# A change to a kernel

A Trainium2 kernel in raw Bass for eight cores. Each change is traced through the code before it is run; then its result is given, and at the end why.

## The inputs

From the reference program:

~~~python
kernel_name = 'mk_decoder_postln_d2_seqx_r4_b2f7f0'
~~~

The reference program's inputs, by name, type and shape, before any split over the cores:

~~~text
x: float32 [2, 1024, 256]
ctx_1024: float32 [2, 77, 256]
fside_1x16xSxS2_0: float32 [1, 16, 1024, 77]
mask_Bx1xSxS2_ik1: int32 [2, 1, 1024, 77]
L0_attn_gamma_h: float32 [256]
L0_attn_wq_h: float32 [256, 512]
L0_attn_wkv_h: float32 [256, 1024]
L0_attn_wo_h: float32 [512, 256]
L0_attn_ln_g: float32 [256]
L0_attn_ln_b: float32 [256]
L0_attn_wqkv_l: float32 [256, 1536]
L0_attn_wo_l: float32 [512, 256]
L0_attn_rt_q: float32 [256]
L0_attn_rt_kv: float32 [256]
L0_xattn_Wq: float32 [256, 256]
L0_xattn_bq: float32 [256]
L0_xattn_Wk: float32 [256, 256]
L0_xattn_bk: float32 [256]
L0_xattn_Wv: float32 [256, 256]
L0_xattn_bv: float32 [256]
L0_xattn_Wo: float32 [256, 256]
L0_ffn_fast_b: float32 [16, 16]
L0_ffn_w_fc: float32 [1024, 256]
L0_ffn_w_proj: float32 [256, 1024]
L0_ffn_u: float32 [1024, 16]
L0_ffn_v: float32 [16, 256]
L0_ffn_gate: float32 []
L1_attn_qkv_w: float32 [768, 256]
L1_attn_temperature: float32 [16, 1, 1]
L1_attn_proj_w: float32 [256, 256]
L1_attn_proj_b: float32 [256]
L1_xattn_w_out: float32 [256, 256]
L1_ffn_v_first: float32 [4, 512, 256]
L1_ffn_capital_shares: float32 [3]
L1_ffn_ln1_w: float32 [256]
L1_ffn_ln1_b: float32 [256]
L1_ffn_ln2_w: float32 [256]
L1_ffn_ln2_b: float32 [256]
L1_ffn_Wr: float32 [256, 256]
L1_ffn_Wv: float32 [256, 256]
L1_ffn_Wo: float32 [256, 256]
L1_ffn_Ws: float32 [256, 256]
L1_ffn_K_rwkv: float32 [2, 256, 1024]
L1_ffn_V_rwkv: float32 [2, 1024, 256]
L1_ffn_conf_rwkv: float32 [2, 256]
L1_ffn_W1: float32 [256, 256]
L1_ffn_W2: float32 [256, 256]
L1_ffn_W3: float32 [256, 256]
L1_ffn_conf_trans: float32 [256]
L1_ffn_w_diff: float32 [256]
L1_ffn_W_aff: float32 [256, 3]
L1_ffn_W_bridge: float32 [256, 256]
~~~

## The kernel

This version passes the check below. Parts that the changes do not touch are left out, as marked.

~~~python
from contextlib import ExitStack
import concourse.bass as bass
from concourse import mybir
F32 = mybir.dt.float32
FR = mybir.dt.float32r
BF16 = mybir.dt.bfloat16
I32 = mybir.dt.int32
ALU = mybir.AluOpType
ACT = mybir.ActivationFunctionType
AXX = mybir.AxisListType.X
P = 128
B, N, D = 2, 1024, 256
T = N // P
U = T // 2
DC = D // P
NC = 512
NH = N // NC
CORES = 8
CPB = CORES // B
NO = N // CPB
TO = NO // P
# ... lines 22 to 26 left out
KEYS = 256
H, DK = 16, 16
WIN = 64
S2 = 77
HG = 4
HID = 1024
HT = HID // P
# ... lines 34 to 44 left out
EXPERT = ("Wr", "Wv", "Wo", "Ws", "W1", "W2", "W3")
NEG = -1.0e30
EPS = 1.0e-5
FIRST_CONSTS = 4
# ... lines 49 to 54 stand in the diff
    def bank(self, k):
        return self.banks[k % len(self.banks)]
def decoder(nc, a, out):
    ctx = ExitStack()
    with ctx:
        def sb(name, cols, dt=F32, parts=P):
# ... lines 61 to 63 left out
        X = sb("X", [T, D])
        with ExitStack() as space:
            OHT = space.enter_context(nc.sbuf_tensor("OHT", [P, NSEL // P, N], FR))
        XN = sb("XN", [T, D])
        XT = sb("XT", [2, DC, NP], FR)
        XO = sb("XO", [TO, D])
        XOT = sb("XOT", [DC, NO])
# ... lines 71 to 78 left out
        ident = sb("ident", [P])
# ... lines 80 to 88 left out
        cols = sb("cols", [32])
# ... lines 90 to 94 left out
        nhalf = sb("nhalf", [32])
        warmed = sb("warmed", [3])
        st = sb("st", [T, 6])
        mv = sb("mv", [T, 2])
        ve = sb("ve", [T])
        rstd = sb("rstd", [T])
# ... lines 101 to 111 left out
        lg = sb("lg", [TO, 8])
        bids = sb("bids", [TO, 3])
        win = sb("win", [TO, 3])
        cc = sb("cc", [TO, 3])
        dd = sb("dd", [TO, 3])
        def overlay(name, off, cols):
            with ExitStack() as space:
                if off:
                    space.enter_context(nc.sbuf_tensor(f"before_{name}", [P, off], F32))
                return space.enter_context(nc.sbuf_tensor(name, [P] + list(cols), FR))
# ... lines 122 to 130 left out
        wqkvP = overlay("wqkvP", 7168, [2, DC, 3 * 512])
        W2P = overlay("W2P", 22016, [HT, D])
        W1P = overlay("W1P", 24064, [DC, HID])
        uW = overlay("uW", 18944, [HT, LRK])
        uS = overlay("uS", 19712, [HID])
# ... lines 136 to 143 stand in the diff
        xoS = overlay("xoS", 28672, [2, DC, NO])
        wkv1P = overlay("wkv1P", 24576, [2, DC, 2 * D])
        R = sb("R", [34816])
        def r(off, *dims, parts=P):
            n = 1
            for d in dims:
                n *= d
            v = R[0:parts, off:off + n]
            if len(dims) == 2:
                return v.rearrange("p (a b) -> p a b", a=dims[0])
            if len(dims) == 3:
                return v.rearrange("p (a b c) -> p a b c", a=dims[0], b=dims[1])
            if len(dims) == 4:
                return v.rearrange("p (a b c d) -> p a b c d", a=dims[0], b=dims[1], c=dims[2])
            return v
# ... lines 159 to 196 left out
        KT = r(0, HG, N)
        QT = r(4096, HG, NO)
        KQ = XN[:].rearrange("p t d -> p (t d)").rearrange("p (s h c) -> p s h c", s=4, h=H)
        V32 = r(16384, T, H, 32)
        Pb = r(20480, PB_SLOTS, 2, 2, NO)
        OTp = r(26624, HG, NO)
        OS = r(28672, NO)
        RC = r(29184, NO)
# ... lines 205 to 207 left out
        kblk1 = r(10656, DC, 8, S2)
        vpad1 = r(30208, H, 32, parts=S2)
# ... lines 210 to 222 stand in the diff
        ST = r(10240, DC, NO)
        TT = r(11264, DC, NO)
        SS2 = r(33792, DC, NO)
        hx = r(30720, 4, NC)
        sqx = r(32768, 2, NC)
        krwH = XT[:].rearrange("p i c n -> p (i c n)")[:, 0:2 * DC * HID].rearrange("p (x c n) -> p x c n", x=2, c=DC)
        PS = ctx.enter_context(nc.psum_tensor("PS", [P, 8, 512], F32))
# ... lines 230 to 232 left out
        A = ring("act_bank", [bk[i] for i in (0, 1, 2, 3)])
        V = ring("dve_bank", [bk[i] for i in (4, 5, 6, 7)])
# ... lines 235 to 241 left out
        R1 = ring("den_bank", [bk[7]])
        PJ = ring("proj_bank", [PS[:, 4:6, 0:D]])
# ... lines 244 to 253 left out
        ld_krw, ld_vrw = sem("ld_krw"), sem("ld_vrw")
        krw_high, krw_split = sem("krw_high"), sem("krw_split")
        vrw_high, vrw_split = sem("vrw_high"), sem("vrw_split")
        xos_high, xos_split = sem("xos_high"), sem("xos_split")
        st_out = sem("st_out")
# ... lines 259 to 282 left out
        ve_ready = sem("ve_ready")
        rstd_ready = sem("rstd_ready")
        xn_ready = sem("xn_ready")
# ... lines 286 to 299 left out
        sq_ready = sem("sq_ready")
# ... lines 301 to 303 left out
        ot_ready = sem("ot_ready")
# ... lines 305 to 309 left out
        lg_ready = sem("lg_ready")
        conf_ready = sem("conf_ready")
        x2_ready = sem("x2_ready")
        own_ready = sem("own_ready")
        tt_ready = sem("tt_ready")
# ... lines 315 to 318 left out
        marks = {}
# ... lines 320 to 336 left out
            def job(self, q):
                return self.n.get(q.name, 0)
            def bank(self, q):
                return q.bank(self.job(q) - 1)
            def take(self, q):
                self.n[q.name] = self.job(q) + 1
                return self.job(q)
            def claim(self, q):
                self.n[q.name] = self.job(q) + 1
                return self.job(q) > len(q.banks)
            def space(self, q):
                return self.job(q) - len(q.banks)
            def total(self, q, k=None):
                return self.job(q) if k is None else k
# ... lines 351 to 353 left out
        def _(pe):
# ... lines 355 to 358 left out
            def accumulate(dst, pairs, first=True, last=True):
                for i, (lhsT, rhs) in enumerate(pairs):
                    ins = mm(dst, lhsT, rhs, start=(first and i == 0), stop=(last and i == len(pairs) - 1))
                return ins
            def split3(wide, moving):
                return [(wide(0), moving(0)), (wide(0), moving(1)), (wide(1), moving(0))]
            def spin(n, s):
                for _ in range(n):
                    mm(s, zeros[:, 0:P], zeros[:], start=True, stop=True)
            def turn(u, src, q=V, spins=0):
# ... lines 369 to 373 left out
                pe.wait_ge(xn_ready, xn[0])
                for c in range(DC):
                    for j in range(2):
                        ins = pe.transpose(s[:, 256 * c + P * j:256 * c + P * j + P],
                                           src[:, 2 * u + j, P * c:P * c + P], ident[:])
                ins.then_inc(q.full, 1)
# ... lines 380 to 396 stand in the diff
                return XT[:, i, c, PAD + P * t:PAD + P * t + P]
            def xh(i, c, n):
                return XT[:, i, c, PAD + NC * n:PAD + NC * n + NC]
            def project(w, rhs):
                return [pair for c in range(DC) for pair in split3(lambda i: w(i, c), lambda i: rhs(i, c))]
            def mark(name, q):
                marks.setdefault(name, []).append(g.job(q))
            def routes(k):
                for n in range(NH):
                    if g.claim(V):
                        pe.wait_ge(V.free, g.space(V))
                    accumulate(g.bank(V), [(rtb[:, k, c], xT0[:, c, NC * n:NC * n + NC]) for c in range(DC)]).then_inc(V.full, 1)
# ... lines 409 to 425 left out
            for n in range(NH):
                pe.wait_ge(xt_ready, U // NH * (n + 1))
# ... lines 428 to 495 left out
            def scores(k):
# ... lines 497 to 500 left out
                for j in range(2):
# ... lines 502 to 507 left out
                    for w in range(2):
                        q = P * i + WIN * w
                        lo = WIN if (i, w) == (0, 0) else WIN * w
                        hi = KEYS - WIN if (i, w) == (T - 1, 1) else WIN * w + 3 * WIN
# ... lines 512 to 758 left out
            def split_T(i):
# ... lines 760 to 768 left out
                src = KQ[:, i % 2 if i < T else 2 + i - T].rearrange("p h c -> p (h c)")
# ... lines 770 to 804 left out
            def self_scores(i):
                hg, kt = i // (T // 2), 2 * (i % (T // 2))
# ... lines 807 to 818 left out
            def self_out(i):
                hg, kt = i // (T // 2), 2 * (i % (T // 2))
# ... lines 821 to 831 left out
            def spread(i):
                pe.wait_ge(O1.free, g.total(O1, i + 1))
                if g.claim(R1):
# ... lines 835 to 846 stand in the diff
                if i < groups:
                    self_scores(i)
# ... lines 849 to 852 left out
            assert 2 * groups % len(S1.banks) == 2
            g.claim(PJ)
            pe.wait_ge(S1.free, 2 * groups - 2)
            project_groups(0, 1)
            spread(HG - 1)
# ... lines 858 to 868 stand in the diff
                            pe.wait_ge(V.free, g.space(V))
                        s = g.bank(V)
                        mm(s[:, 0:4 * S2], xo(m, t), kblk1[:, m, 4 * hh:4 * hh + 4].rearrange("p h k -> p (h k)"),
# ... lines 872 to 908 left out
            turn_sums(0)
            cross_probs(1, 1)
# ... lines 911 to 924 stand in the diff
                if g.claim(q):
                    pe.wait_ge(q.free, g.space(q))
                s = g.bank(q)
                if spins:
                    spin(spins, s)
                    pe.wait_ge(A.free, turned_own)
                for m in range(DC):
                    ins = accumulate(s[:, NO * m:NO * m + NO], [(w7[:, w, c, P * m:P * m + P], src(c)) for c in range(DC)])
# ... lines 933 to 939 stand in the diff
            wide(V, Wv, own)
            if g.claim(A):
                pe.wait_ge(A.free, g.space(A))
# ... lines 943 to 965 stand in the diff
            ins.then_inc(V.full, 1)
            wide(V, W1, own)
            pe.wait_ge(krw_split, 1)
            pe.wait_ge(xos_split, 1)
            for x in range(2):
                for i in range(HT // 2):
# ... lines 972 to 974 left out
                    for j in range(2):
                        m = 2 * i + j
                        ins = accumulate(s[:, NO * j:NO * j + NO], project(
# ... lines 978 to 994 stand in the diff
            s = g.bank(V)
# ... lines 996 to 1002 stand in the diff
        def _(sp):
            g = Eng(sp)
            for u in range(U):
                sp.dma_start(X[:, 2 * u:2 * u + 2], a["x"][256 * u:256 * u + 256, :].rearrange("(t p) d -> p t d", p=P)).then_inc(ld_x[u], 16)
            sp.dma_start(xT0, a["xT"].rearrange("(c p) n -> p c n", p=P)).then_inc(ld_xT, 16)
            for j in range(3):
                cut_j = slice(512 * j, 512 * j + 512)
                sp.dma_start(wqkv[:, :, cut_j], a["wqkv_l"][:, cut_j].rearrange("(c p) n -> p c n", p=P)).then_inc(ld_wqkv[j], 16)
            sp.dma_start(ctxT[:], a["ctxT"].rearrange("(c p) n -> p c n", p=P)).then_inc(ld_ctx, 16)
            sp.dma_start(ctxV[:], a["ctx"]).then_inc(ld_ctx, 16)
# ... lines 1013 to 1023 left out
            ):
                sp.dma_start(dst, src).then_inc(ld_once, 16)
            sp.dma_start(W1T, a["w_fcT"].rearrange("(c p) n -> p c n", p=P)).then_inc(ld_fc, 16)
            sp.dma_start(W2T, a["w_projT"].rearrange("(c p) n -> p c n", p=P)).then_inc(ld_proj, 16)
            sp.wait_ge(SR.full, 2 * T)
            for dst, src in ((lr_v, a["v"]), (lr_u, a["uT"]), (lr_fb, a["fbT"])):
                sp.dma_start(dst, src).then_inc(ld_low, 16)
            sp.wait_ge(V.full, g.total(V, marks["l0"][0]))
            sp.dma_start(maskI, a["maskT"]).then_inc(ld_mask, 16)
            sp.wait_ge(SO.full, NH * DC)
            sp.dma_start(wqkv1, a["qkv1T"].rearrange("(c p) n -> p c n", p=P)).then_inc(ld_wqkv1, 16)
            sp.wait_ge(projp_zero, 1)
            for h in range(H):
                sp.dma_start(projp[32 * (h % HG):32 * (h % HG) + DK, h // HG], a["projT"][DK * h:DK * h + DK, :]).then_inc(ld_w1, 16)
            sp.dma_start(projp[DK:DK + 1, 0], a["proj_b"]).then_inc(ld_w1, 16)
            sp.wait_ge(V.full, g.total(V, marks["qk"][-1]))
# ... lines 1040 to 1056 stand in the diff
            def seq(ins):
                steps[0] += 1
                ins.then_inc(const_ready, 1)
# ... lines 1060 to 1064 left out
            seq(pool.memset(nhalf[:], -0.5))
            seq(pool.memset(ident[:], 0.0))
            sel(ident[:], ALU.not_equal, 1.0, 0, [[-1, P]], 1)
# ... lines 1068 to 1079 stand in the diff
                    seq(pool.memset(upto[:], -1.0))
                if u == 1:
                    sel(upto[:], ALU.is_ge, 0.0, 0, [[-1, P]], 1)
            assert steps[0] == MASK_CONSTS, steps[0]
            for j in range(3):
                pool.wait_ge(wqkv_high, j + 1)
                cut_j = slice(512 * j, 512 * j + 512)
                pool.tensor_tensor(wqkvP[:, 1, :, cut_j], wqkv[:, :, cut_j], wqkvP[:, 0, :, cut_j].bitcast(F32), ALU.subtract).then_inc(wqkv_split, 1)
# ... lines 1088 to 1105 left out
            pool.tensor_tensor(rn0[:], ss0[:], nhalf[:, 0:T], ALU.pow).then_inc(rn0_ready, 1)
# ... lines 1107 to 1113 left out
            pool.tensor_tensor(xw0[:, 1], xw[:, 0], xw0[:, 0].bitcast(F32), ALU.subtract).then_inc(xw0_split, 1)
            for k in range(WD):
                pool.wait_ge(rs_ready, (k + 1))
                i, h = k // 2, 4 * (k % 2)
                pool.tensor_tensor(E[:, i % 2, h:h + 4], E[:, i % 2, h:h + 4],
                                         rs[:, i % 2, h:h + 4].unsqueeze(2).to_broadcast([P, 4, KEYS]), ALU.mult).then_inc(e_norm, 1)
# ... lines 1120 to 1125 left out
                if 4 <= k < 6:
                    for p in (2 * k - 8, 2 * k - 7):
                        pool.wait_ge(wo_high, p + 1)
                        pool.tensor_tensor(woP[:, 1, p], wo_l[:, p], woP[:, 0, p].bitcast(F32), ALU.subtract).then_inc(wo_split, 1)
                if k % 2 == 1 and 0 <= k // 2 - 1 < T:
                    i = k // 2 - 1
                    pool.wait_ge(OR.free, i + 1)
                    pool.tensor_tensor(oTL[:, :, P * i:P * i + P], oTs, oTH[:, :, P * i:P * i + P].bitcast(F32), ALU.subtract).then_inc(ot_low, 1)
# ... lines 1134 to 1138 left out
            pool.tensor_copy(kbP[:, 0, :, :, 0:S2], kblk0[:]).then_inc(w_step, 1)
            pool.wait_ge(w_step, 2)
            pool.tensor_tensor(kbP[:, 1, :, :, 0:S2], kblk0[:], kbP[:, 0, :, :, 0:S2].bitcast(F32), ALU.subtract).then_inc(kb_split, 1)
# ... lines 1142 to 1150 left out
            for i in range(T + 1):
# ... lines 1152 to 1155 left out
                pool.tensor_tensor(rqk[:, cols_i], rqk[:, cols_i], nhalf[:, cols_i], ALU.pow).then_inc(rqk_ready, 1)
# ... lines 1157 to 1160 left out
                pool.tensor_copy(vpad1.rearrange("p (i e) c -> p i e c", e=2)[:, :, e, DK * e:DK * e + DK],
                                 ctxV[:].rearrange("p (i e d) -> p i e d", e=2, d=DK)[:, :, e]).then_inc(kv1_ready, 1)
# ... lines 1163 to 1193 stand in the diff
                act.activation(XT[:, 0, :, PAD + 256 * u:PAD + 256 * u + 256], xy[:, u % 2], ACT.Copy).then_inc(xhi_ready, 1)
            def evac_T(u):
                k = turned[0]
                turned[0] += 1
                job = marks["turn"][U + k]
                act.wait_ge(V.full, job)
                act.activation(XT[:, 0, :, PAD + 256 * u:PAD + 256 * u + 256],
                               V.bank(job - 1).rearrange("p (c n) -> p c n", c=DC), ACT.Copy).then_inc(xth_ready, 1)
            def square(t):
                act.activation(junkq[:, t], X[:, t], ACT.Square, accum_out=ss0[:, t:t + 1]).then_inc(ss_ready, 1)
            def route_rows(k):
                if k:
                    act.wait_ge(V.free, g.total(V, marks["scol"][0]))
                for n in range(NH):
                    job = marks["srow"][k] - NH + 1 + n
                    act.wait_ge(V.full, job)
                    act.activation(Srow[:, k, NC * n:NC * n + NC], V.bank(job - 1), ACT.Copy).then_inc(V.free, 1)
            def weights_high(j):
                act.wait_ge(ld_wqkv[j], 16)
                act.activation(wqkvP[:, 0, :, 512 * j:512 * j + 512], wqkv[:, :, 512 * j:512 * j + 512], ACT.Copy).then_inc(wqkv_high, 1)
# ... lines 1214 to 1269 left out
            def window_exp(k):
# ... lines 1271 to 1276 left out
                for j in range(2):
                    for e in range(2):
                        x = h + 2 * j + e
                        ins = act.activation(E[:, i % 2, x], s[:, e, j], ACT.Exp,
                                             bias=nm[:, i % 2, x:x + 1], accum_out=sm[:, i % 2, x:x + 1])
# ... lines 1282 to 1308 left out
            for n in range(NH):
                if n == 1:
                    act.activation(warmed[:, 0:1], ones[:, 0:1], ACT.Silu)
                for m in range(DC):
# ... lines 1313 to 1317 left out
                    act.activation(qH[:, m, NC * n:NC * n + NC], V.bank(job - 1), ACT.Identity,
                                   bias=cols[:, 6 + m:7 + m]).then_inc(qh_ready, 1)
# ... lines 1320 to 1364 left out
            def split_evac(i):
                act.wait_ge(A.full, g.take(A))
                s = g.bank(A).rearrange("p (g n) -> p g n", g=HG)
                dst = KT[:, :, P * i:P * i + P] if i < T else QT[:, :, P * (i - T):P * (i - T) + P]
                act.activation(dst, s, ACT.Copy).then_inc(A.free, 1)
            act.wait_ge(A.full, g.total(A, marks["relu"][-1]))
            act.wait_ge(ld_wqkv1, 16)
            act.activation(wkv1P[:, 0], wqkv1[:, :, D:3 * D], ACT.Copy).then_inc(w_step, 1)
            zero = ones[:, 0:1].unsqueeze(2)
            pads = KQ.rearrange("p s h c -> p (s h) c")
            act.activation(pads[:, :, DK:32], zero.to_broadcast([P, 4 * H, 32 - DK]), ACT.Copy, scale=0.0).then_inc(kq_zero, 1)
            act.activation(projp, zero.to_broadcast([P, 4, D]), ACT.Copy, scale=0.0).then_inc(projp_zero, 1)
            act.wait_ge(kq_zero, 1)
            act.activation(pads[:, 0:2 * H, DK:DK + 1], zero.to_broadcast([P, 2 * H, 1]), ACT.Copy).then_inc(kq_zero, 1)
# ... lines 1379 to 1396 left out
                    act.activation(warmed[:, 1:2], ones[:, 0:1], ACT.Exp)
            for k in range(HG * T):
# ... lines 1399 to 1405 stand in the diff
                act.activation(SC[:, t, half], SC[:, t, half], ACT.Exp, scale=DK ** -0.5).then_inc(sc_exp, 1)
            def cross_evac(k):
                for i in (2 * (k % 2), 2 * (k % 2) + 1):
                    act.wait_ge(A.full, g.take(A))
                    s = g.bank(A)
                    act.activation(PTx[:, k // 2, 4 * i:4 * i + 4], s[0:S2].rearrange("p (h q) -> p h q", h=4),
                                   ACT.Copy).then_inc(A.free, 1)
            cross_exp(0)
            for k in range(2 * TO):
                if k + 1 < 2 * TO:
                    cross_exp(k + 1)
                cross_evac(k)
                if k >= 2:
# ... lines 1419 to 1438 stand in the diff
                    k = HT // 2 * x + i
                    if k >= 4:
                        act.wait_ge(sq_ready, NH * HT + k - 3)
# ... lines 1442 to 1449 stand in the diff
            g = Eng(dve)
            def done(ins):
# ... lines 1452 to 1463 stand in the diff
                    else:
                        tt(Y, s, scale[:].unsqueeze(1).to_broadcast([P, 2, D]), ALU.mult).then_inc(q.free, 1)
                        dve.wait_ge(q.free, g.total(q))
                        tt(to[:, 2 * u:2 * u + 2], Y, x, ALU.add).then_inc(dve_step, g.step())
                        dve.wait_ge(dve_step, g.steps())
                for j in range(2):
                    ins = dve.bn_stats(st[:, 2 * u + j], to[:, 2 * u + j])
                ins.then_inc(dve_step, g.step())
                dve.wait_ge(dve_step, g.steps())
                for j in range(2):
                    ins = dve.bn_aggr(mv[:, 2 * u + j], st[:, 2 * u + j])
# ... lines 1475 to 1482 stand in the diff
                dve.wait_ge(rstd_ready, (unit[0]))
# ... lines 1484 to 1496 stand in the diff
                    dve.wait_ge(xt_ready, u - 1)
                s = A.bank(marks["turn"][u] - 1).rearrange("p (c n) -> p c n", c=DC)
                for c in range(DC):
                    ins = ts(xy[:, u % 2, c], s[:, c], cols[:, c:c + 1], cols[:, 2 + c:3 + c], ALU.mult, ALU.add)
                ins.then_inc(A.free, 1)
            def low_scaled(u):
                dve.wait_ge(xhi_ready, u + 1)
                tt(XT[:, 1, :, PAD + 256 * u:PAD + 256 * u + 256], xy[:, u % 2],
                   XT[:, 0, :, PAD + 256 * u:PAD + 256 * u + 256].bitcast(F32), ALU.subtract).then_inc(xt_ready, 1)
            turned = [0]
            def split_T(u):
# ... lines 1508 to 1510 left out
                tt(XT[:, 1, :, PAD + 256 * u:PAD + 256 * u + 256], g.bank(V).rearrange("p (c n) -> p c n", c=DC),
                   XT[:, 0, :, PAD + 256 * u:PAD + 256 * u + 256].bitcast(F32), ALU.subtract).then_inc(V.free, 1)
# ... lines 1513 to 1740 left out
            for t in range(T + 1):
# ... lines 1742 to 1754 left out
                if t < T:
                    if t >= 2:
                        dve.wait_ge(A.full, g.total(A, marks["split"][t - 2]))
                    ts(KQ[:, t % 2, :, 0:DK], heads(s, 0), rqk[:, t:t + 1], None, ALU.mult).then_inc(qs_ready, 1)
                    dve.tensor_copy(V32[:, t, :, 0:DK], heads(s, 1)).then_inc(q.free, 1)
                else:
                    for j in range(TO):
                        ins = stt(KQ[:, 2 + j, :, 0:DK], heads(s, j), rqk[:, T + j:T + j + 1],
                                  tinv[:].unsqueeze(2).to_broadcast([P, H, DK]), ALU.mult, ALU.mult)
                        ins.then_inc(V.free if j == TO - 1 else qs_ready, 1)
            for hg in range(HG):
                if hg:
                    dve.wait_ge(ot_ready, hg)
# ... lines 1768 to 1778 stand in the diff
                for i in range(2 * (k % 2), 2 * (k % 2) + 2):
                    dve.wait_ge(V.full, g.take(V))
                    s = g.bank(V)[:, 0:4 * S2].rearrange("p (h k) -> p h k", h=4)
                    tt(SC[:, t, 4 * i:4 * i + 4], s, biasb[:, t, 4 * i:4 * i + 4], ALU.add).then_inc(V.free, 1)
# ... lines 1783 to 1790 left out
            def cross_out(t):
# ... lines 1792 to 1794 left out
                tt(oT1[:, :, P * t:P * t + P], s[:, 0:2 * P].rearrange("p (m q) -> p m q", m=DC), RT[:, t], ALU.mult).then_inc(V.free, 1)
# ... lines 1796 to 1799 left out
            for k in range(1, 2 * TO):
                cross_sum(k)
# ... lines 1802 to 1823 stand in the diff
                dve.wait_ge(V.full, g.take(V))
                s = g.bank(V)[:, 0:8 * TO].rearrange("p (t c) -> p t c", c=8)
                dve.tensor_copy(lg[:, :, 0:7], s[:, :, 0:7]).then_inc(V.free, 1)
                dve.wait_ge(V.free, g.total(V))
                dve.memset(lg[:, :, 7:8], 0.0).then_inc(lg_ready, 1)
                dve.wait_ge(conf_ready, 1)
                conf = lg[:, :, 0:3]
                def step(ins):
                    ins.then_inc(dve_step, g.step())
                    dve.wait_ge(dve_step, g.steps())
                step(tt(bids[:], conf, cap[:].unsqueeze(1).to_broadcast([P, TO, 3]), ALU.mult))
                step(tt(bids[:], bids[:], lg[:, :, 3:4].to_broadcast([P, TO, 3]), ALU.mult))
                step(tt(bids[:], bids[:], lg[:, :, 4:7], ALU.add))
                b0, b1, b2 = (bids[:, :, i:i + 1] for i in range(3))
                tt(win[:, :, 0:1], b0, b1, ALU.is_ge)
                tt(cc[:, :, 0:1], b0, b2, ALU.is_ge)
                tt(win[:, :, 1:2], b1, b0, ALU.is_gt)
                tt(cc[:, :, 1:2], b1, b2, ALU.is_ge)
                tt(win[:, :, 2:3], b2, b0, ALU.is_gt)
                tt(cc[:, :, 2:3], b2, b1, ALU.is_gt)
                step(ts(dd[:], conf, 1e-6, None, ALU.add))
                tt(win[:], win[:], cc[:], ALU.mult)
# ... lines 1846 to 1851 stand in the diff
                    k = HT // 2 * x + i
                    done(tt(sqx[:, k % 2], hx[:, k % 4], hx[:, k % 4], ALU.mult))
# ... lines 1854 to 1878 stand in the diff
    from concourse import mybir as _mybir
    from concourse.bass_utils import run_bass_kernel_spmd as _run
# ... lines 1881 to 1903 left out
    for core in range(CORES):
        e, quarter = core // CPB, core % CPB
        own = slice(NO * quarter, NO * quarter + NO)
# ... lines 1907 to 1920 left out
~~~

## The check

Each version is built for the chip and then run in the instruction-level simulator with its race detector on. The run must end, and the outputs must be finite and agree with the reference within bounds. A version can fail by a data race, a semaphore race, a deadlock, NaN or inf, wrong values, a read of memory that it has not written, or a refusal by the build. The simulator fills memory that was never written with NaN and refuses most reads of bytes that still belong to an earlier tile.

## Change 1, to the kernel above

~~~diff
--- before.py
+++ after.py
@@ -49,6 +49,11 @@
 MASK_CONSTS = 6
 CONSTS = 19
 ONCE = 10
+A_NORM = 4 * U + 1
+B_NORM = 4 * U + 3
+B_RESID = 4 * U + 5
+C_NORM = 4 * U + 6
+D_NORM = 4 * U + 8
 class Ring:
     def __init__(self, name, banks, full, free):
         self.name, self.banks, self.full, self.free = name, banks, full, free
@@ -136,8 +141,8 @@
         zW = overlay("zW", 20736, [2, DC, LRK])
         zS = overlay("zS", 16384, [N])
         SQ = overlay("SQ", 0, [NH, 2, HT, NC])
-        krwL = overlay("krwL", 20480, [2, DC, HID])
-        vrwH = overlay("vrwH", 11888, [2, HT, D])
+        krwL = overlay("krwL", 11888, [2, DC, HID])
+        vrwH = overlay("vrwH", 20480, [2, HT, D])
         vrwL = overlay("vrwL", 24576, [2, HT, D])
         heH = overlay("heH", 0, [2, HT, NO])
         heL = overlay("heL", 4096, [2, HT, NO])
@@ -210,13 +215,13 @@
         w_out = r(5120, DC, D)
         biasb = r(8192, TO, H, S2)
         SC = r(2256, TO, H, S2)
-        PTx = r(11888, 2, H, P, parts=S2)
+        PTx = r(20480, 2, H, P, parts=S2)
         oT1 = r(28672, DC, NO)
         RT = r(29184, TO, DC, P)
         RX = r(30720, TO, H, DK)
         XP = r(29696, TO, D)
         w7 = r(16384, 7, DC, D)
-        Krw = r(20480, 2, DC, HID)
+        Krw = r(11888, 2, DC, HID)
         Vrw = r(24576, 2, HT, D)
         SG = r(8192, DC, NO)
         G = r(9216, DC, NO)
@@ -380,17 +385,26 @@
                 mark("turn", q)
             def await_turned():
                 pe.wait_ge(V.free, g.total(V, marks["turn"][-1]))
-            def turn_own(src, ready=0, spins=0):
+            def turn_own(src):
                 if g.claim(A):
                     pe.wait_ge(A.free, g.space(A))
                 s = g.bank(A)
-                if ready:
-                    spin(spins, s)
-                    pe.wait_ge(xn_ready, ready)
                 for c in range(DC):
                     for j in range(TO):
                         ins = pe.transpose(s[:, NO * c + P * j:NO * c + P * j + P], src[:, j, P * c:P * c + P], ident[:])
                 ins.then_inc(A.full, 1)
+            def turn_tiles(src, ready, spins=0):
+                for j in range(TO):
+                    if g.claim(A):
+                        pe.wait_ge(A.free, g.space(A))
+                    s = g.bank(A)
+                    if j == 0:
+                        spin(spins, s)
+                    pe.wait_ge(xn_ready, ready + j)
+                    for c in range(DC):
+                        ins = pe.transpose(s[:, P * c:P * c + P], src[:, j, P * c:P * c + P], ident[:])
+                    ins.then_inc(A.full, 1)
+                    mark("tile", A)
             def xo(c, t):
                 return XOT[:, c, P * t:P * t + P]
             def xt(i, c, t):
@@ -835,12 +849,12 @@
                     pe.wait_ge(R1.free, g.space(R1))
                 mm(g.bank(R1)[:, 0:NO], selden[:], OS, start=True, stop=True).then_inc(R1.full, 1)
             def project_groups(lo, hi):
-                pe.wait_ge(ot_ready, hi)
                 for j in range(TO):
+                    pe.wait_ge(ot_ready, hi + (j if hi == HG else 0))
                     ins = accumulate(g.bank(PJ)[:, j], [(OTp[:, i, P * j:P * j + P], projp[:, i]) for i in range(lo, hi)],
                                      first=(lo == 0), last=(hi == HG))
-                if hi == HG:
-                    ins.then_inc(PJ.full, 1)
+                    if hi == HG:
+                        ins.then_inc(PJ.full, 1)
             for i in range(groups + 2):
                 if 1 <= i < 3:
                     spin(4, O1.banks[0])
@@ -858,11 +872,11 @@
             project_groups(1, HG - 1)
             project_groups(HG - 1, HG)
             pe.wait_ge(S1.free, g.total(S1))
-            turn_own(XO, ready=4 * U + 1, spins=14)
-            pe.wait_ge(A.free, g.total(A))
+            turn_tiles(XO, A_NORM, spins=7)
             pe.wait_ge(PJ.free, g.total(PJ))
             pe.wait_ge(kv1_ready, 2 + DC)
             def cross_scores(t):
+                pe.wait_ge(A.free, g.total(A, marks["tile"][t]))
                 for m in range(DC):
                     for hh in range(2):
                         if g.claim(V):
@@ -911,14 +925,11 @@
             cross_values(1)
             turn_sums(1)
             pe.wait_ge(ld_wout, 16)
-            if g.claim(V):
-                pe.wait_ge(V.free, g.space(V))
-            s = g.bank(V)
             for j in range(TO):
+                if g.claim(V):
+                    pe.wait_ge(V.free, g.space(V))
                 pe.wait_ge(V.free, g.total(V, marks["ov"][j]))
-                ins = accumulate(s[:, D * j:D * j + D], [(oT1[:, c, P * j:P * j + P], w_out[:, c]) for c in range(DC)])
-            ins.then_inc(V.full, 1)
-            mark("cross", V)
+                accumulate(g.bank(V)[:, 0:D], [(oT1[:, c, P * j:P * j + P], w_out[:, c]) for c in range(DC)]).then_inc(V.full, 1)
             Wr, Wv, Wo, Ws, W1, W2, W3 = range(7)
             def wide(q, w, src, spins=0):
                 turned_own = g.job(A)
@@ -933,7 +944,7 @@
                 ins.then_inc(q.full, 1)
             def own(c):
                 return XOT[:, c]
-            turn_own(XN, ready=4 * U + 2, spins=15)
+            turn_tiles(XN, B_NORM, spins=4)
             pe.wait_ge(ld_w7, 16 * 7)
             wide(A, Wr, own, spins=4)
             mark("sg", A)
@@ -943,23 +954,24 @@
             state = g.bank(A)
             accumulate(state[:, 0:NO], [(w7[:, Ws, c, 0:P], own(c)) for c in range(DC)])
             pe.wait_ge(V.free, g.total(V))
-            if g.claim(V):
-                pe.wait_ge(V.free, g.space(V))
-            s = g.bank(V)
             for j in range(TO):
-                ins = accumulate(s[:, D * j:D * j + D], [(G[:, c, P * j:P * j + P], w7[:, Wo, c]) for c in range(DC)])
-            ins.then_inc(V.full, 1)
+                if g.claim(V):
+                    pe.wait_ge(V.free, g.space(V))
+                accumulate(g.bank(V)[:, 0:D], [(G[:, c, P * j:P * j + P], w7[:, Wo, c]) for c in range(DC)]).then_inc(V.full, 1)
             accumulate(state[:, NO:2 * NO], [(w7[:, Ws, c, P:2 * P], own(c)) for c in range(DC)]).then_inc(A.full, 1)
             mark("st", A)
+            turn_tiles(XN, C_NORM, spins=2)
+            turned_own = g.job(A)
             pe.wait_ge(A.free, g.total(A, marks["st"][0]))
             wide(A, W2, lambda c: ST[:, c])
             mark("ss2", A)
-            turn_own(XN, ready=4 * U + 4, spins=2)
-            turned_own = g.job(A)
             if g.claim(V):
                 pe.wait_ge(V.free, g.space(V))
             s = g.bank(V)
             spin(4, s)
+            if g.claim(V):
+                pe.wait_ge(V.free, g.space(V))
+            s = g.bank(V)
             pe.wait_ge(A.free, turned_own)
             for t in range(TO):
                 ins = accumulate(s[:, 8 * t:8 * t + 7], [(xo(c, t), gatew[:, c, 0:7]) for c in range(DC)])
@@ -978,17 +990,6 @@
                             lambda w, c: (krwH, krwL)[w][:, x, c, P * m:P * m + P], lambda w, c: xoS[:, w, c]))
                     ins.then_inc(A.full, 1)
                     mark("expert_relu", A)
-            pe.wait_ge(vrw_split, 1)
-            for x in range(2):
-                pe.wait_ge(sq_ready, NH * HT + HT // 2 * (x + 1))
-                if g.claim(V):
-                    pe.wait_ge(V.free, g.space(V))
-                s = g.bank(V)
-                for j in range(TO):
-                    ins = accumulate(s[:, D * j:D * j + D], [pair for k in range(HT) for pair in split3(
-                        lambda w: (heH, heL)[w][:, x, k, P * j:P * j + P], lambda w: (vrwH, vrwL)[w][:, x, k])])
-                ins.then_inc(V.full, 1)
-            mark("expert", V)
             pe.wait_ge(tt_ready, 1)
             if g.claim(V):
                 pe.wait_ge(V.free, g.space(V))
@@ -996,7 +997,22 @@
             for j in range(TO):
                 ins = accumulate(s[:, D * j:D * j + D], [(TT[:, c, P * j:P * j + P], w7[:, W3, c]) for c in range(DC)])
             ins.then_inc(V.full, 1)
-            mark("end", V)
+            def expert_out(x, j, dst):
+                return accumulate(dst, [pair for k in range(HT) for pair in split3(
+                    lambda w: (heH, heL)[w][:, x, k, P * j:P * j + P], lambda w: (vrwH, vrwL)[w][:, x, k])])
+            pe.wait_ge(vrw_split, 1)
+            pe.wait_ge(sq_ready, NH * HT + HT // 2)
+            if g.claim(V):
+                pe.wait_ge(V.free, g.space(V))
+            s = g.bank(V)
+            for j in range(TO):
+                ins = expert_out(0, j, s[:, D * j:D * j + D])
+            ins.then_inc(V.full, 1)
+            pe.wait_ge(sq_ready, NH * HT + HT)
+            for j in range(TO):
+                if g.claim(V):
+                    pe.wait_ge(V.free, g.space(V))
+                expert_out(1, j, g.bank(V)[:, 0:D]).then_inc(V.full, 1)
             pe.wait_ge(V.free, g.total(V))
             pe.wait_ge(A.free, g.total(A))
         @block.sync
@@ -1040,17 +1056,18 @@
             sp.dma_start(w_out, a["w_out"].rearrange("(c p) n -> p c n", p=P)).then_inc(ld_wout, 16)
             for t in range(TO):
                 sp.dma_start(biasb[:, t], a["fside"][:, P * t:P * t + P, :].rearrange("h q k -> q h k")).then_inc(ld_bias[t], 16)
+            for x in range(2):
+                sp.dma_start(Krw[:, x], a["K_rwkv"][x].rearrange("(c p) n -> p c n", p=P)).then_inc(ld_krw, 16)
             sp.wait_ge(O1.full, HG)
             for w in EXPERT:
                 sp.dma_start(w7[:, EXPERT.index(w)], a[w].rearrange("(c p) n -> p c n", p=P)).then_inc(ld_w7, 16)
-            for x in range(2):
-                sp.dma_start(Krw[:, x], a["K_rwkv"][x].rearrange("(c p) n -> p c n", p=P)).then_inc(ld_krw, 16)
-            sp.wait_ge(PJ.full, 1)
+            sp.wait_ge(PJ.full, TO)
             for x in range(2):
                 sp.dma_start(Vrw[:, x], a["V_rwkv"][x].rearrange("(c p) n -> p c n", p=P)).then_inc(ld_vrw, 16)
-            sp.wait_ge(xn_ready, 4 * U + 5)
-            sp.dma_start(out.rearrange("(t p) d -> p t d", p=P), XO[:]).then_inc(st_out, 16)
-            sp.wait_ge(st_out, 16)
+            for t in range(TO):
+                sp.wait_ge(xn_ready, D_NORM + t)
+                sp.dma_start(out[P * t:P * t + P, :], XO[:, t]).then_inc(st_out, 16)
+            sp.wait_ge(st_out, 16 * TO)
         @block.gpsimd
         def _(pool):
             steps = [0]
@@ -1068,12 +1085,17 @@
             assert steps[0] == FIRST_CONSTS
             g = Eng(pool)
             norm = [0]
-            def rstd_unit(u=None, n=2):
-                k = norm[0]
+            def rstd_unit():
+                u = norm[0] % U
                 norm[0] += 1
-                u = k % U if u is None else u
-                pool.wait_ge(ve_ready, (k + 1))
-                pool.tensor_tensor(rstd[:, 2 * u:2 * u + n], ve[:, 2 * u:2 * u + n], nhalf[:, 0:n], ALU.pow).then_inc(rstd_ready, 1)
+                pool.wait_ge(ve_ready, norm[0])
+                pool.tensor_tensor(rstd[:, 2 * u:2 * u + 2], ve[:, 2 * u:2 * u + 2], nhalf[:, 0:2], ALU.pow).then_inc(rstd_ready, 1)
+            def rstd_tiles(n=1):
+                for t in range(TO):
+                    norm[0] += 1
+                    pool.wait_ge(ve_ready, norm[0])
+                    cut_t = slice(t, t + 1 + TO * (n - 1), TO)
+                    pool.tensor_tensor(rstd[:, cut_t], ve[:, cut_t], nhalf[:, 0:n], ALU.pow).then_inc(rstd_ready, 1)
             for u in range(U):
                 rstd_unit()
                 if u == 0:
@@ -1163,31 +1185,41 @@
             for m in range(DC):
                 pool.tensor_tensor(kblk1[:, m], ctxT[:, m].unsqueeze(1).to_broadcast([P, 8, S2]),
                                    headm[:].unsqueeze(2).to_broadcast([P, 8, S2]), ALU.mult).then_inc(kv1_ready, 1)
-            rstd_unit(0)
+            pool.wait_ge(V.full, g.total(V, marks["qk"][-1]))
+            pool.wait_ge(ld_krw, 32)
+            for x in range(2):
+                pool.tensor_copy(krwH[:, x], Krw[:, x]).then_inc(krw_high, 1)
+            rstd_tiles()
             for k in range(2 * TO):
                 t, half = k // 2, slice(8 * (k % 2), 8 * (k % 2) + 8)
                 pool.wait_ge(mx_ready, k + 1)
                 pool.tensor_tensor(SC[:, t, half], SC[:, t, half], mx[:, t, half].unsqueeze(2).to_broadcast([P, 8, S2]), ALU.subtract).then_inc(sc_shift, 1)
-            rstd_unit(0, 4)
-            rstd_unit(0)
+            rstd_tiles(2)
+            rstd_tiles()
+            pool.wait_ge(xn_ready, C_NORM + 1)
             pool.tensor_tensor(XO[:], XO[:], XP, ALU.add).then_inc(x2_ready, 1)
-            rstd_unit(0)
-            assert norm[0] == 4 * U + 4, norm[0]
+            rstd_tiles()
+            assert norm[0] == 4 * U + 4 * TO, norm[0]
         @block.scalar
         def _(act):
             g = Eng(act)
             act.dma_start(cols[:, 14:26], a["vecB"]).then_inc(ld_routes, 16)
             act.dma_start(cols[:, 0:10], a["vecA"]).then_inc(ld_routes, 16)
-            def evac_own(scale=None, bias=None):
+            def evac_own():
                 act.wait_ge(A.full, g.take(A))
-                s = g.bank(A).rearrange("p (c n) -> p c n", c=DC)
-                for c in range(DC):
+                act.activation(XOT[:], g.bank(A).rearrange("p (c n) -> p c n", c=DC), ACT.Copy).then_inc(A.free, 1)
+            def evac_tiles(scale=None, bias=None):
+                for t in range(TO):
+                    act.wait_ge(A.full, g.take(A))
+                    s = g.bank(A)[:, 0:D].rearrange("p (c n) -> p c n", c=DC)
+                    cut_t = slice(P * t, P * t + P)
                     if scale is None:
-                        ins = act.activation(XOT[:, c], s[:, c], ACT.Copy)
+                        ins = act.activation(XOT[:, :, cut_t], s, ACT.Copy)
                     else:
-                        ins = act.activation(XOT[:, c], s[:, c], ACT.Identity, scale=cols[:, scale + c:scale + c + 1],
-                                             bias=cols[:, bias + c:bias + c + 1])
-                ins.then_inc(A.free, 1)
+                        for c in range(DC):
+                            ins = act.activation(XOT[:, c, cut_t], s[:, c], ACT.Identity, scale=cols[:, scale + c:scale + c + 1],
+                                                 bias=cols[:, bias + c:bias + c + 1])
+                    ins.then_inc(A.free, 1)
             turned = [0]
             def high_scaled(u):
                 act.wait_ge(A.free, g.take(A))
@@ -1399,7 +1431,7 @@
                 act.wait_ge(S1.full, g.take(S1))
                 s = g.bank(S1)
                 act.activation(Pb[:, k % PB_SLOTS].rearrange("p e k n -> p (e k n)"), s.rearrange("p b n -> p (b n)"), ACT.Exp).then_inc(S1.free, 1)
-            evac_own()
+            evac_tiles()
             def cross_exp(k):
                 t, half = k // 2, slice(8 * (k % 2), 8 * (k % 2) + 8)
                 act.wait_ge(sc_shift, k + 1)
@@ -1419,20 +1451,21 @@
                     act.wait_ge(A.full, g.take(A))
                     act.activation(RT[:, k - 2], g.bank(A)[:, 0:2 * P].rearrange("p (m q) -> p m q", m=DC), ACT.Copy).then_inc(A.free, 1)
             act.activation(warmed[:, 2:3], ones[:, 0:1], ACT.Sigmoid)
-            act.wait_ge(ld_krw, 32)
-            for x in range(2):
-                act.activation(krwH[:, x], Krw[:, x], ACT.Copy).then_inc(krw_high, 1)
-            evac_own(18, 20)
-            for dst, fn in ((SG, ACT.Sigmoid), (ST, ACT.Copy), (SS2, ACT.Sigmoid)):
+            act.wait_ge(ld_vrw, 32)
+            act.wait_ge(V.full, g.total(V, marks["ov"][-1]))
+            act.activation(vrwH[:, 0], Vrw[:, 0], ACT.Copy).then_inc(vrw_high, 1)
+            evac_tiles(18, 20)
+            act.activation(vrwH[:, 1], Vrw[:, 1], ACT.Copy).then_inc(vrw_high, 1)
+            for dst, fn in ((SG, ACT.Sigmoid), (ST, ACT.Copy)):
                 act.wait_ge(A.full, g.take(A))
                 act.activation(dst, g.bank(A).rearrange("p (m n) -> p m n", m=DC), fn).then_inc(A.free, 1)
-                if dst is SG:
-                    act.wait_ge(ld_vrw, 32)
-                    for x in range(2):
-                        act.activation(vrwH[:, x], Vrw[:, x], ACT.Copy).then_inc(vrw_high, 1)
-            evac_own(22, 24)
+            evac_tiles(22, 24)
             act.wait_ge(A.free, g.total(A))
             act.activation(xoS[:, 0], XOT[:], ACT.Copy).then_inc(xos_high, 1)
+            act.wait_ge(A.full, g.take(A))
+            act.activation(SS2, g.bank(A).rearrange("p (m n) -> p m n", m=DC), ACT.Sigmoid).then_inc(A.free, 1)
+            act.wait_ge(lg_ready, 1)
+            act.activation(lg[:, :, 0:4], lg[:, :, 0:4], ACT.Sigmoid).then_inc(conf_ready, 1)
             for x in range(2):
                 for i in range(HT // 2):
                     act.wait_ge(A.full, g.take(A))
@@ -1442,8 +1475,6 @@
                     act.activation(hx[:, k % 4], g.bank(A), ACT.Relu).then_inc(A.free, 1)
                     act.wait_ge(A.free, g.total(A))
                     act.activation(heH[:, x, 2 * i:2 * i + 2].rearrange("p m n -> p (m n)"), hx[:, k % 4], ACT.Square).then_inc(sqh_ready, 1)
-            act.wait_ge(lg_ready, 1)
-            act.activation(lg[:, :, 0:4], lg[:, :, 0:4], ACT.Sigmoid).then_inc(conf_ready, 1)
         @block.vector
         def _(dve):
             tt, ts, stt = dve.tensor_tensor, dve.tensor_scalar, dve.scalar_tensor_tensor
@@ -1452,12 +1483,12 @@
                 ins.then_inc(dve_step, g.step())
                 dve.wait_ge(dve_step, g.steps())
             unit = [0]
-            def stats(u, q=None, of=X, to=None, scale=None, again=False):
+            def stats(u, q=None, of=X, to=None, scale=None):
                 x = of[:, 2 * u:2 * u + 2]
                 to = of if to is None else to
                 if q is not None:
                     dve.wait_ge(q.full, g.take(q))
-                    s = g.bank(q) if q is PJ else g.bank(q).rearrange("p (t d) -> p t d", t=2)
+                    s = g.bank(q).rearrange("p (t d) -> p t d", t=2)
                     if scale is None:
                         tt(to[:, 2 * u:2 * u + 2], s, x, ALU.add).then_inc(q.free, 1)
                         dve.wait_ge(q.free, g.total(q))
@@ -1475,8 +1506,6 @@
                 ins.then_inc(dve_step, g.step())
                 dve.wait_ge(dve_step, g.steps())
                 ins = ts(ve[:, 2 * u:2 * u + 2], mv[:, 2 * u:2 * u + 2, 1], EPS, None, ALU.add)
-                if again:
-                    ins = ts(ve[:, 2:4], mv[:, 0:2, 1], 1.0 + EPS, EPS * EPS, ALU.mult, ALU.add)
                 ins.then_inc(ve_ready, 1)
             def normalise(u, dst, src=X):
                 unit[0] += 1
@@ -1484,13 +1513,22 @@
                 for t in (2 * u, 2 * u + 1):
                     ins = ts(dst[:, t], src[:, t], mv[:, t, 0:1], rstd[:, t:t + 1], ALU.subtract, ALU.mult)
                 ins.then_inc(xn_ready, 1)
-            def normalise_both():
-                unit[0] += 1
-                dve.wait_ge(rstd_ready, unit[0])
-                for dst, k in ((XN, 2), (XO, 0)):
-                    for t in range(TO):
-                        ins = ts(dst[:, t], XO[:, t], mv[:, t, 0:1], rstd[:, k + t:k + t + 1], ALU.subtract, ALU.mult)
-                    ins.then_inc(xn_ready, 1)
+            def tile_stats(t, x, again=False):
+                done(dve.bn_stats(st[:, t], x[:, t]))
+                done(dve.bn_aggr(mv[:, t], st[:, t]))
+                if again:
+                    ts(ve[:, TO + t:TO + t + 1], mv[:, t, 1:2], 1.0 + EPS, EPS * EPS, ALU.mult, ALU.add)
+                ts(ve[:, t:t + 1], mv[:, t, 1:2], EPS, None, ALU.add).then_inc(ve_ready, 1)
+            def tile_sum(t, to, again=False):
+                dve.wait_ge(V.full, g.take(V))
+                tt(to[:, t], g.bank(V)[:, 0:D], XO[:, t], ALU.add).then_inc(V.free, 1)
+                dve.wait_ge(V.free, g.total(V))
+                tile_stats(t, to, again)
+            def tile_norm(dst, src=XO, k=0):
+                for t in range(TO):
+                    unit[0] += 1
+                    dve.wait_ge(rstd_ready, unit[0])
+                    ts(dst[:, t], src[:, t], mv[:, t, 0:1], rstd[:, k + t:k + t + 1], ALU.subtract, ALU.mult).then_inc(xn_ready, 1)
             def scale_turned(u):
                 dve.wait_ge(A.full, g.total(A, marks["turn"][u]))
                 if u >= 2:
@@ -1768,11 +1806,26 @@
                 dve.wait_ge(O1.full, g.take(O1))
                 dve.tensor_copy(OS, g.bank(O1)[:, 0:NO]).then_inc(O1.free, 1)
                 dve.wait_ge(R1.full, g.take(R1))
-                dve.reciprocal(RC, g.bank(R1)[:, 0:NO]).then_inc(R1.free, 1)
-                dve.wait_ge(R1.free, g.total(R1))
-                tt(OTp[:, hg], OS, RC, ALU.mult).then_inc(ot_ready, 1)
-            stats(0, PJ, XO)
-            normalise(0, XO, XO)
+                if hg < HG - 1:
+                    dve.reciprocal(RC, g.bank(R1)[:, 0:NO]).then_inc(R1.free, 1)
+                    dve.wait_ge(R1.free, g.total(R1))
+                    tt(OTp[:, hg], OS, RC, ALU.mult).then_inc(ot_ready, 1)
+                if hg == 1:
+                    for x in range(2):
+                        dve.wait_ge(krw_high, x + 1)
+                        ins = tt(krwL[:, x], Krw[:, x], krwH[:, x].bitcast(F32), ALU.subtract)
+                    ins.then_inc(krw_split, 1)
+            for t in range(TO):
+                cut_t = slice(P * t, P * t + P)
+                done(dve.reciprocal(RC[:, cut_t], g.bank(R1)[:, cut_t]))
+                tt(OTp[:, HG - 1, cut_t], OS[:, cut_t], RC[:, cut_t], ALU.mult).then_inc(ot_ready, 1)
+            g.take(PJ)
+            for t in range(TO):
+                dve.wait_ge(PJ.full, t + 1)
+                done(tt(XO[:, t], g.bank(PJ)[:, t], XO[:, t], ALU.add))
+                tile_stats(t, XO)
+            dve.memset(dd[:, 0:1, 0:1], 0.0).then_inc(PJ.free, 1)
+            tile_norm(XO)
             def cross_max(k):
                 t, half = k // 2, slice(8 * (k % 2), 8 * (k % 2) + 8)
                 dve.wait_ge(ld_bias[t], 16)
@@ -1802,22 +1855,23 @@
                 if k == 2:
                     cross_out(0)
             cross_out(1)
-            stats(0, V, XO, again=True)
-            normalise_both()
-            for x in range(2):
-                dve.wait_ge(krw_high, x + 1)
-                ins = tt(krwL[:, x], Krw[:, x], krwH[:, x].bitcast(F32), ALU.subtract)
-            ins.then_inc(krw_split, 1)
-            dve.wait_ge(xn_ready, 4 * U + 3)
-            dve.wait_ge(A.free, g.total(A, marks["sg"][0]))
-            dve.wait_ge(V.full, g.take(V))
-            tt(G, g.bank(V).rearrange("p (m n) -> p m n", m=DC), SG, ALU.mult).then_inc(V.free, 1)
-            stats(0, V, XO, XP)
-            normalise(0, XN, XP)
+            for t in range(TO):
+                tile_sum(t, XO, again=True)
+            tile_norm(XN, k=TO)
+            for t in range(TO):
+                ins = ts(XO[:, t], XO[:, t], mv[:, t, 0:1], rstd[:, t:t + 1], ALU.subtract, ALU.mult)
+            ins.then_inc(xn_ready, 1)
             for x in range(2):
                 dve.wait_ge(vrw_high, x + 1)
                 ins = tt(vrwL[:, x], Vrw[:, x], vrwH[:, x].bitcast(F32), ALU.subtract)
             ins.then_inc(vrw_split, 1)
+            dve.wait_ge(xn_ready, B_RESID)
+            dve.wait_ge(A.free, g.total(A, marks["sg"][0]))
+            dve.wait_ge(V.full, g.take(V))
+            tt(G, g.bank(V).rearrange("p (m n) -> p m n", m=DC), SG, ALU.mult).then_inc(V.free, 1)
+            for t in range(TO):
+                tile_sum(t, XP)
+            tile_norm(XN, XP)
             dve.wait_ge(xos_high, 1)
             tt(xoS[:, 1], XOT[:], xoS[:, 0].bitcast(F32), ALU.subtract).then_inc(xos_split, 1)
             def shares():
@@ -1846,6 +1900,12 @@
                 step(dve.reciprocal(dd[:], dd[:]))
                 step(tt(dd[:], dd[:], conf, ALU.mult))
                 step(tt(cc[:], dd[:], win[:], ALU.mult))
+            shares()
+            dve.wait_ge(V.full, g.take(V))
+            dve.wait_ge(A.free, g.total(A, marks["ss2"][0]))
+            tt(TT, g.bank(V).rearrange("p (m n) -> p m n", m=DC), SS2, ALU.mult).then_inc(V.free, 1)
+            dve.wait_ge(V.free, g.total(V))
+            dve.memset(dd[:, 0:1, 0:1], 0.0).then_inc(tt_ready, 1)
             for x in range(2):
                 for i in range(HT // 2):
                     dve.wait_ge(A.free, g.total(A, marks["expert_relu"][HT // 2 * x + i]))
@@ -1854,25 +1914,21 @@
                     dve.wait_ge(sqh_ready, NH * HT + k + 1)
                     tt(heL[:, x, 2 * i:2 * i + 2].rearrange("p m n -> p (m n)"), sqx[:, k % 2],
                        heH[:, x, 2 * i:2 * i + 2].rearrange("p m n -> p (m n)").bitcast(F32), ALU.subtract).then_inc(sq_ready, 1)
-            shares()
-            dve.wait_ge(V.full, g.take(V))
-            dve.wait_ge(A.free, g.total(A, marks["ss2"][0]))
-            tt(TT, g.bank(V).rearrange("p (m n) -> p m n", m=DC), SS2, ALU.mult).then_inc(V.free, 1)
-            dve.wait_ge(V.free, g.total(V))
-            dve.memset(dd[:, 0:1, 0:1], 0.0).then_inc(tt_ready, 1)
-            for x in range(3):
+            dve.wait_ge(x2_ready, 1)
+            for x in (2, 0):
                 dve.wait_ge(V.full, g.take(V))
+                dve.wait_ge(V.free, g.job(V) - 1)
                 s = g.bank(V).rearrange("p (t d) -> p t d", t=2)
-                if x == 0:
-                    dve.wait_ge(x2_ready, 1)
-                else:
-                    dve.wait_ge(V.free, g.total(V, g.job(V) - 1))
                 for t in range(TO):
                     ins = stt(XO[:, t], s[:, t], cc[:, t, x:x + 1], XO[:, t], ALU.mult, ALU.add)
                 ins.then_inc(V.free, 1)
             dve.wait_ge(V.free, g.total(V))
-            stats(0, None, XO)
-            normalise(0, XO, XO)
+            for t in range(TO):
+                dve.wait_ge(V.full, g.take(V))
+                stt(XO[:, t], g.bank(V)[:, 0:D], cc[:, t, 1:2], XO[:, t], ALU.mult, ALU.add).then_inc(V.free, 1)
+                dve.wait_ge(V.free, g.total(V))
+                tile_stats(t, XO)
+            tile_norm(XO)
 def kernel(**inputs):
     import numpy as _np
     import concourse.bacc as _bacc
~~~

### Trace

1. The diff in order.
- Constants A_NORM=17, B_NORM=19, B_RESID=21, C_NORM=22, D_NORM=24 (U=4).
- Layout: Krw/krwL move to 11888; vrwH and PTx move to 20480.
- PE: `turn_tiles` does one A job per tile. `project_groups` waits on `ot_ready` per tile and gives PJ.full per tile. The cross and Wo products become two V jobs each. The C turn moves ahead of W2, a second V claim follows `spin(4, s)`, W3 moves ahead of the experts, and expert 1 is split by tile.
- SP: Krw loads earlier, PJ.full is awaited at TO, and the output is stored per tile.
- Pool: krwH copies and `rstd_tiles`.
- ACT: `evac_tiles`, vrwH timing, SS2 after the C turn, gate sigmoid before relu.
- DVE: per-tile sums, stats and norms, krwL inside the head loop, earlier `shares` and TT, new final order.

2. Constants against `xn_ready`. It stands at 16 beforehand. The A `tile_norm` gives 17, 18; B's XN norm gives 19, 20; the single XO increment gives 21; C gives 22, 23; D gives 24, 25. These match 17, 19, 21, 22 and 24. Pool's norm count is 16 + 4 calls × 2 = 24, and the assert wants `4 * U + 4 * TO` = 24. For `rstd_tiles(2)`, slice(t, t+3, 2) takes columns t and t+2, which `tile_stats(again=True)` writes as `ve[:, t]` and `ve[:, TO + t]`. This closes.

3. Layout. Krw is 2·2·1024 = 4096 columns, 11888..15984. kblk1 is 2·8·77 = 1232 from 10656, ending exactly at 11888. V32 starts at 16384. PTx and vrwH cover 20480..24576, formerly Pb slots; Vrw starts at 24576. Is PTx written while `self_out` still reads Pb? ACT writes it after A.full of cross transposes, which PE issues after the self attention, and the Trainium skill's TensorE page states that matmuls complete in program order. Is vrwH written while PTx is read? ACT waits `V.full, g.total(V, marks["ov"][-1])` first. Both close. Any other tenant of 11888..15984 at the early Krw load lies in left-out lines and stays undecided.

4. krwH, the first 4096 columns of XT. Pool waits for V.full at the last "qk" job, then `ld_krw` 32. In layer 1 PE reads XT in projections before that job. DVE waits `krw_high` x+1 before overwriting Krw in place with krwL. Pool's `tensor_copy` to an FR tile stays in SBUF. Nothing in this wait chain needs the DVE work behind it.

5. Last head group. For hg=3 neither R1.free nor R1.full is touched beyond the wait, so R1.free ends at 3. Does PE reuse bank 7 too early, or wait for 4? `spread(HG - 1)` is R1's fourth job and needs only space 3. PE later waits `PJ.free, g.total(PJ)` = 1; the DVE memset giving it follows `done(...)` on both reciprocals and both sums. `ot_ready` goes 3, 4, 5, and PE's last group waits 4 then 5. PJ.full goes 1, 2, with SP waiting on 2. PJ tiles sit in banks 4 and 5, so a DVE read of one and a PE write of the other do not collide.

6. A ring order. PE, from B on: two tile turns, SG, ST, two C turns, SS2, eight expert jobs. ACT: `evac_tiles(18, 20)`, SG, ST, `evac_tiles(22, 24)`, SS2, then relu. The orders agree. ACT's gate sigmoid waits `lg_ready`, whose gate product PE issues before the expert jobs, so no cycle arises here.

7. V ring tail. Let J be PE's job count just before the gate. PE:
`if g.claim(V): pe.wait_ge(V.free, g.space(V))`, `s = g.bank(V)`, `spin(4, s)`, then again `if g.claim(V): ...`, `s = g.bank(V)`.
`claim` raises the count each time, even when used in an `if`. So the spin takes job J+1 and the gate J+2. `spin` only calls `mm(s, zeros..., start=True, stop=True)` and gives no V.full increment. Does DVE skip that job?

8. DVE in `shares`: `dve.wait_ge(V.full, g.take(V))`, `s = g.bank(V)[:, 0:8 * TO]`. One take, nothing skipped. Counting from the cross product to the end:
- PE claims: 2 cross, 1 Wv, 2 Wo, 1 spin, 1 gate, 1 W1, 1 W3, 1 expert 0, 2 expert 1 = 12.
- DVE takes and V.free increments: 2 tile sums, 1 G, 2 tile sums, 1 gate, 1 TT, 2 in `for x in (2, 0)`, 2 final tiles = 11.
In the passing code the same stretch is PE 1+1+1+1+1+2+1 = 8 and DVE 1+1+1+1+1+3 = 8. So the constant base is equal and the new surplus of one is real.

9. Consequence for banks. The gate increment makes V.full J+1; DVE takes J+1 and reads bank index J%4, the spin bank, holding products of zeros. The gate lies in (J+1)%4. TT then reads the gate's bank and later takes stay one bank behind. The logits and everything after are wrong, though finite as far as the printed lines show.

10. Does a race come of the shift? PE job n writes index (n-1)%4 after V.free ≥ n-4, and DVE job n-4 read that same index. DVE job n reads it after V.full ≥ n, raised by PE job n+1, later than PE job n's write. PE job n+4 writes it again only after DVE job n. Every pair is ordered, so no bank conflict follows.

11. Where does progress stop? Gate J+2, W1 J+3, W3 J+4, expert 0 J+5, expert 1 J+6 and J+7: spaces J-2 up to J+3. DVE frees J+1 (gate), J+2 (TT, then `tt_ready`), J+3 and J+4 (x=2, 0). W3 needs `tt_ready`, and TT needs V.full J+2, given by W1: met. DVE's final takes J+5 and J+6 need V.full J+5 and J+6, given by expert 1's two jobs: met. DVE's last V.free value is J+6.

12. PE's end: `pe.wait_ge(V.free, g.total(V))`. PE's count is J+7. No printed instruction remains that raises V.free past J+6, as DVE ends with `tile_norm(XO)`. The wait is never met on any schedule.

13. Remaining place: SP stores tiles at `xn_ready` 24 and 25 and waits 32 on `st_out`; those complete, though with wrong data.

14. Weighing. The uncounted spin claim gives two faults: wrong gate, TT and expert operands, and a final PE wait one above the highest V.free value. The run has to end before outputs are compared, so the hang is met first and is certain. The forecast is a hang on PE's closing V.free wait.

Verdict before the run: it deadlocks (chance of passing: 3 in 100).

### Result

The version deadlocked.

~~~text
DeadlockException: Deadlock detected!
simulate(): machine quiescent with 5 timeline(s) still parked — deadlock:
  Core 0: PE is stuck at I-2725 (EventSemaphore, just after kernel.py:366): dve_bank_free (Sem103) is 80 and must be >= 81. Everything found on this core that adds to it has run; DVE I-4841 (TensorScalarPtr, kernel.py:1928) is the last in program order.
  Core 0: ACT is stuck at I-4858 (EventSemaphore, just after kernel.py:1477): barrier_Pool_Activation_PE_DVE_SP_release (Sem97) is 0 and must be >= 1. PL I-4867 (EventSemaphore) would add 4, but comes 1 instruction after I-4866, where PL is stuck.
  Core 0: PL is stuck at I-4866 (EventSemaphore, just after kernel.py:1098): barrier_Pool_Activation_PE_DVE_SP_gather (Sem96) is 3 and must be >= 4. PE I-4859 (Drain, just after kernel.py:366) would add 1, but comes 2 instructions after I-2725, where PE is stuck.
  Core 0: SP is stuck at I-4864 (EventSemaphore, just after kernel.py:1069): barrier_Pool_Activation_PE_DVE_SP_release (Sem97) is 0 and must be >= 1. PL I-4867 (EventSemaphore) would add 4, but comes 1 instruction after I-4866, where PL is stuck.
  Core 0: DVE is stuck at I-4862 (EventSemaphore, just after kernel.py:1531): barrier_Pool_Activation_PE_DVE_SP_release (Sem97) is 0 and must be >= 1. PL I-4867 (EventSemaphore) would add 4, but comes 1 instruction after I-4866, where PL is stuck.
~~~

## Trying a fix

Steps 7, 8 and 12 found this. The message's 81 is PE's total, J+7, and its 80 is DVE's last release, J+6, so J is 74. The repair keeps one claim for spin and gate, which also restores bank agreement; the other printed spins claim once.

~~~diff
--- before.py
+++ after.py
@@ -970,7 +970,4 @@
             s = g.bank(V)
             spin(4, s)
-            if g.claim(V):
-                pe.wait_ge(V.free, g.space(V))
-            s = g.bank(V)
             pe.wait_ge(A.free, turned_own)
             for t in range(TO):
~~~

PE then claims 11 jobs from the cross product on, against 11 takes and releases on DVE, so the closing wait asks for 80 and every take reads its own bank. The gate overwrites the spin's bank with start set. W1 to the last expert tile need releases J-2 to J+2, which DVE supplies in order. Left-out tenants of the moved ranges and a value error hidden by the deadlock remain possible. Chance of passing: 88 in 100.

The patched version passed the check.

The run confirms that with one claim for spin and gate the run ends and the outputs agree; the patched version was not run on a chip. The patch cures the fault and gives up nothing of the change: spin and per-tile work stay. One clause of the try is false: "the other printed spins claim once". `spin(4, O1.banks[0])` has no claim at its call; it names a fixed bank and so adds nothing to a ring's count.

## Why change 1 failed

The deciding rule comes from the code: `claim` raises the count at each call, so when V's frees are awaited in total each claim needs one V.free increment, and DVE gives one only for a job that it takes. Before the change a single claim covered `spin(4, s)` and the gate product, and the gate's increment served both. On a chip the wait would hang too: by the code no instruction is left to raise the semaphore.

The trace in hindsight. Steps 7, 8, 11 and 12 decided it, and they hold: the uncounted claim, 12 against 11, and the closing wait one above the last V.free.

Step 8's recount of the passing code holds at 8 and 8. Step 9's wrong values follow from the code, but the failing run reached no comparison of outputs. The patched version lacks that second fault as well, since the extra claim is gone.

The doubt in step 3 about other tenants of 11888..15984 rested on left-out lines. The patched version keeps that layout and passed the check.

To carry over. When a change adds a bank claim, count claims on the producer against takes and frees on the consumer. Where the frees are awaited in total, as V's are at the end here, each claim needs a free increment, or that wait cannot be met. Where both sides choose the bank by their own count, the takes must also keep step with the claims. The number of full increments per claim may differ, as on `PJ`, where one claim has two.
